# A change to a kernel

A Trainium2 kernel in raw Bass. Each change is traced through the code before it is run; then its result is given, and at the end why.

## The inputs

From the reference program:

~~~python
kernel_name = 'mk_conv_preact_d4_conv_nhwc128_r2_e324a9'
~~~

The reference program's inputs, by name, type and shape:

~~~text
x: float32 [1, 256, 256, 64]
L0_conv_mask: float32 [1, 256, 256]
L0_conv_norm_w: float32 [64]
L0_conv_norm_b: float32 [64]
L0_conv_w_left: float32 [64, 64]
L0_conv_w_right: float32 [64, 64]
L0_conv_w_lgate: float32 [64, 64]
L0_conv_w_rgate: float32 [64, 64]
L0_conv_w_ogate: float32 [64, 64]
L0_conv_onorm_w: float32 [64]
L0_conv_onorm_b: float32 [64]
L0_conv_w_out: float32 [64, 64]
L1_conv_norm_a: float32 [64]
L1_conv_norm_b: float32 [64]
L1_conv_Wl: float32 [64, 64]
L1_conv_bl: float32 [64]
L1_conv_Wr: float32 [64, 64]
L1_conv_br: float32 [64]
L1_conv_Wlg: float32 [64, 64]
L1_conv_blg: float32 [64]
L1_conv_Wrg: float32 [64, 64]
L1_conv_brg: float32 [64]
L1_conv_Wog: float32 [64, 64]
L1_conv_bog: float32 [64]
L1_conv_on_a: float32 [64]
L1_conv_on_b: float32 [64]
L1_conv_Wo: float32 [64, 64]
L1_conv_bo: float32 [64]
L2_conv_mask: float32 [1, 256, 256]
L2_conv_w_a_p: float32 [64, 64]
L2_conv_b_a_p: float32 [64]
L2_conv_w_a_g: float32 [64, 64]
L2_conv_b_a_g: float32 [64]
L2_conv_w_b_p: float32 [64, 64]
L2_conv_b_b_p: float32 [64]
L2_conv_w_b_g: float32 [64, 64]
L2_conv_b_b_g: float32 [64]
L2_conv_w_g: float32 [64, 64]
L2_conv_b_g: float32 [64]
L2_conv_w_z: float32 [64, 64]
L2_conv_b_z: float32 [64]
L2_conv_ln_in_scale: float32 [64]
L2_conv_ln_in_bias: float32 [64]
L2_conv_ln_out_scale: float32 [64]
L2_conv_ln_out_bias: float32 [64]
L3_conv_ln_in_g: float32 [64]
L3_conv_ln_in_b: float32 [64]
L3_conv_ln_out_g: float32 [64]
L3_conv_ln_out_b: float32 [64]
L3_conv_Wl: float32 [64, 64]
L3_conv_bl: float32 [64]
L3_conv_Wr: float32 [64, 64]
L3_conv_br: float32 [64]
L3_conv_Wo: float32 [64, 64]
L3_conv_bo: float32 [64]
L3_conv_Wlg: float32 [64, 64]
L3_conv_blg: float32 [64]
L3_conv_Wrg: float32 [64, 64]
L3_conv_brg: float32 [64]
L3_conv_Wog: float32 [64, 64]
L3_conv_bog: float32 [64]
~~~

## The kernel

This version passes the check below. Parts that the changes do not touch are left out, as marked.

~~~python
from contextlib import ExitStack
import concourse.bass as bass
from concourse import mybir
F32 = mybir.dt.float32
BF16 = mybir.dt.bfloat16
F16 = mybir.dt.float16
ALU = mybir.AluOpType
ACT = mybir.ActivationFunctionType
P = 128
N = 256
C = 64
HALF = 32
NT = N // P
BLK = 16
COLS = 2048
NCH = N * N // 2 // COLS
# ... lines 17 to 20 left out
TOKENS = N * N // 2
W_SCALE = 1024.0
CREDIT = 64
LAYERS = [
    dict(k_is_b=True, masked=True, low=True, left_a=True, gate_first=True, div=1.0),
    dict(k_is_b=False, masked=False, low=False, left_a=False, gate_first=True, div=float(N)),
    dict(k_is_b=True, masked=True, low=False, left_a=True, gate_first=False, div=1.0),
    dict(k_is_b=False, masked=False, low=False, left_a=True, gate_first=False, div=1.0),
# ... lines 29 to 49 left out
def build(nc, x_in, masks, consts, params, out):
    ctx = ExitStack()
    with ctx:
# ... lines 53 to 61 left out
        XHA = nc.dram_tensor("XHA", [4, C, NT, N // 2, P], F16).ap()
        OS = nc.dram_tensor("OS", [NT, N // 16, P, 2, 256], F32).ap()
        LR = sb("LR", [P, NT, C, N])
        LRb = LR[:, :, :, :].rearrange("p t c m -> p (t c m)").bitcast(BF16)[:, 0:NT * C * N] \
            .rearrange("p (t c m) -> p t c m", t=NT, c=C)
        flat = LR[:, :, :, :].rearrange("p t c m -> p (t c m)")
        class Arena:
            def __init__(self, at=0):
                self.at = at
            def take(self, cols):
                v = flat[:, self.at:self.at + cols]
                self.at += cols
                assert self.at <= NT * C * N
                return v
        kept0 = sb("kept0", [P, HALF * N])
# ... lines 77 to 79 left out
        squares = [sb(f"squares{i}", [P, 4 * N]) for i in range(2)]
        rings = [[sb(f"{name}s", [P, 2 * BANK])[:, :], square[:, :]] for name, square in zip(("sig", "msg"), squares)]
        sig, msg = ([v[:, i * 256:(i + 1) * 256].rearrange("p (c m) -> p c m", c=C) for v in ring for i in range(4)]
                    for ring in rings)
        sum1 = sb("sum1", [P, NT, 2 * N])
        sum2 = sb("sum2", [P, NT, 2 * N])
        mask_sb = sb("mask_sb", [P, NT, N])
# ... lines 87 to 94 left out
        squares_out = sb("squares_out", [P, COLS], BF16)
# ... lines 96 to 111 left out
        prep = sem("prep")
# ... lines 113 to 136 left out
        squares_ready = sem("squares_ready")
        summed = sem("summed")
        sums_cleared = sem("sums_cleared")
# ... lines 140 to 156 left out
        def advance(*counts):
            for sem_, n in counts:
                sem_.n += n
# ... lines 160 to 162 left out
        def load_parameters(sp, number):
            sp.dma_start(prms[number % 2][:, :], params[number]).then_inc(prep.s, 16)
            if LAYERS[number]["masked"]:
                sp.dma_start(mask_sb[:, :, :], masks[number // 2]).then_inc(prep.s, 16)
# ... lines 167 to 213 left out
        def fold(number):
            prm, vec, wog, unscale = prms[number % 2], vector_of(number), wogs[number % 2], unscales[number % 2]
            whigh, wlow = halves_of_w[number % 2]
            wout_c, bias_c, late = wout_cs[number % 2], bias_cs[number % 2], not LAYERS[number]["gate_first"]
# ... lines 218 to 266 left out
            def row(dve):
                if late:
                    dve.wait_ge(late_folded.s, late_folded.n + 1)
                    dve.tensor_copy(wout_c[:, :], centered_w).then_inc(late_folded.s, 1)
                    dve.tensor_tensor(bias_c, biased_w, vec(V_BO), ALU.add).then_inc(late_folded.s, 1)
# ... lines 272 to 294 left out
        def advance_fold(number):
            advance((weights, 16), (folded, 5))
            if not LAYERS[number]["gate_first"]:
                advance((folded, 1), (late_folded, 3))
# ... lines 299 to 312 left out
        with nc.Block() as block:
# ... lines 314 to 320 left out
            def _(act):
                act.dma_start(kst[:, :], consts).then_inc(prep.s, 16)
# ... lines 323 to 329 left out
        with nc.Block() as block:
            @block.sync
            def _(sp):
# ... lines 333 to 337 left out
                for h in range(2):
                    sp.wait_ge(enter_paired.s, enter_paired.n + NCH - 3 + h)
                    load_xt_chunk(sp, h, h, LAYERS[0]["k_is_b"])
            @block.tensor
            def _(pe):
# ... lines 343 to 351 left out
                pe.wait_ge(prep.s, prep.n + 48)
# ... lines 353 to 379 left out
            def _(dve):
# ... lines 381 to 391 left out
                def prepare_weights(t):
                    if t == 8:
                        dve.wait_ge(prep.s, prep.n + 48)
# ... lines 395 to 406 left out
        advance((prep, 48))
        advance_fold(0)
        advance(*((landed[h], 4 * NCH) for h in range(4)), (stored[0], 4 * NCH), (stored[1], 4 * NCH),
                (enter_paired, NCH), (enter_turned, 4 * NCH), (enter_copied, 4 * NCH), (enter_counted, 4 * NCH))
        def prepare(number, layer):
            mean, var = small[:, 0:1], small[:, 1:2]
            dev, second, logarithm, a, b, cb = (small[:, i:i + 1] for i in range(2, 8))
            from_sums, sum_of_x = number > 0, LAYERS[number - 1]["gate_first"]
            total, squared_total = small[:, 8:9], small[:, 9:10]
            with nc.Block() as block:
# ... lines 417 to 432 left out
                def _(dve):
                    if from_sums:
# ... lines 435 to 439 left out
                        if sum_of_x:
                            dve.tensor_scalar(mean, total, 1.0 / TOKENS, None, ALU.mult).then_inc(step.s, 1)
                            dve.tensor_scalar(dev, total, 1.0 / TOKENS, shift, ALU.mult, ALU.add) \
# ... lines 443 to 450 left out
                        dve.scalar_tensor_tensor(var, squared_total, 1.0 / TOKENS, second, ALU.mult, ALU.add) \
# ... lines 452 to 458 left out
                    dve.scalar_tensor_tensor(second, dev, dev, var, ALU.mult, ALU.add).then_inc(step.s, 1)
# ... lines 460 to 465 left out
            advance((step, 11))
            if from_sums:
                advance((summed_up, 5))
        def norm(block, number, layer):
            ar = Arena(6 * COLS)
            xa = xt_chunks
            high, low = ([ar.take(COLS // 2).bitcast(F16), v[:, :, :].rearrange("p t n -> p (t n)").bitcast(F16)]
                         for v in (sum1, sum2))
# ... lines 474 to 562 left out
            def _(dve):
                def scale(t):
                    dve.wait_ge(rooted.s, rooted.n + t + 1)
                    dve.wait_ge(lows_ready.s, lows_ready.n + t - 3)
                    dve.scalar_tensor_tensor(yc[t % 4], banks[t % 3][:, :], cb, rs[t % 3], ALU.add, ALU.mult).then_inc(normed.s, 1)
                def halve(t):
# ... lines 569 to 574 left out
                    dve.tensor_scalar(to, y, X_SCALE, None, ALU.add).then_inc(highs_ready.s, 1)
                    dve.wait_ge(highs_ready.s, highs_ready.n + t + 1)
                    dve.scalar_tensor_tensor(rest, y, X_SCALE, to, ALU.add, ALU.subtract).then_inc(lows_ready.s, 1)
# ... lines 578 to 584 left out
            advance(*((loaded[h], 32 * len(range(h, from_dram, 3))) for h in range(3)), (stored[2], 16 * (NCH - from_dram)), (stored[0], per * NCH // 2), (stored[1], per * NCH // 2),
# ... lines 586 to 588 left out
        def project(block, number, layer, half):
            k_is_b, masked = layer["k_is_b"], layer["masked"]
# ... lines 591 to 594 left out
            each = 2 if masked else 1
# ... lines 596 to 602 left out
            def _(sp):
                if half == 1:
                    sp.wait_ge(stored[1].s, stored[1].n)
                    sp.wait_ge(summed.s, summed.n)
# ... lines 607 to 618 left out
            def _(pe):
# ... lines 620 to 632 left out
                with pe.Fori(0, NCH // 4) as i:
                    for h in range(4):
                        pe.wait_ge(landed[h].s, landed[h].n + 32 * i + 32)
                        if masked:
# ... lines 637 to 645 left out
                        for two in range(2):
                            for q in (2 * two, 2 * two + 1):
# ... lines 648 to 652 left out
                            for q in (2 * two, 2 * two + 1):
# ... lines 654 to 660 left out
            def _(act):
                if half == 0:
                    act.preload_act_table_set("sigmoid_and_others")
                if masked:
                    with act.Fori(0, NCH // 4) as i:
                        for h in range(4):
                            for g in range(8):
                                group = 32 * i + 8 * h + g
                                act.wait_ge(projected.s, projected.n + group + 1)
                                if half == 1 and g >= 4:
                                    act.wait_ge(summed.s, summed.n)
# ... lines 672 to 677 left out
                else:
                    with act.Fori(0, NCH // 4) as i:
                        for h in range(4):
                            for q in range(4):
                                unit = 16 * i + 4 * h + q
                                act.wait_ge(projected.s, projected.n + unit + 1)
                                if half == 1 and q >= 2:
                                    act.wait_ge(summed.s, summed.n)
# ... lines 686 to 688 left out
            if masked:
                @block.gpsimd
                def _(pool):
                    with pool.Fori(0, NCH // 4) as i:
                        for h in range(4):
                            for g in by_pool:
# ... lines 695 to 697 left out
                                if half == 1 and g >= 4:
                                    pool.wait_ge(summed.s, summed.n)
# ... lines 700 to 704 left out
            def _(dve):
# ... lines 706 to 709 left out
                if masked:
# ... lines 711 to 741 left out
            advance(*((landed[h], 8 * NCH) for h in range(4)), (projected, 4 * each * NCH), (gates_ready, 4 * each * NCH),
                    (products_ready, 4 * each * NCH))
            if masked:
                advance((gates_masked, 6 * NCH), (gate_masked_v, 2 * NCH))
# ... lines 746 to 750 left out
        class Homes:
            def __init__(self, number):
                layer = LAYERS[number]
                low, end, gate_first = layer["low"], number == len(LAYERS) - 1, layer["gate_first"]
# ... lines 755 to 765 left out
        def kept(half, ut, low):
            if low:
                v = flat[:, (8 + 2 * ut) * COLS:(10 + 2 * ut) * COLS] if half == 0 else kept0[:, ut * 4096:(ut + 1) * 4096]
                return v.bitcast(BF16).rearrange("p (c j) -> p c j", j=N)
            return (kept0[:, :] if ut == 0 else flat[:, 0:HALF * N]).rearrange("p (c j) -> p c j", j=N)
# ... lines 771 to 792 left out
        def contract(block, number, layer):
# ... lines 794 to 798 left out
            more = number + 1 < len(LAYERS)
# ... lines 800 to 803 left out
            def _(pe):
                pe.wait_ge(products_ready.s, products_ready.n)
                for e, (piece, g) in enumerate(parts):
# ... lines 807 to 815 left out
                    for c in range(4):
                        ch = 16 * cq + 4 * g + c
                        for kt in range(NT):
                            last = pe.matmul(banks[e % 3][:, c * N:(c + 1) * N],
                                             src[:, kt, off_a + ch, ut * P:(ut + 1) * P],
                                             src[:, kt, off_b + ch, :], start=kt == 0, stop=kt == NT - 1)
                    last.then_inc(contracted.s, 1)
            @block.scalar
            def _(act):
                for e, (piece, g) in enumerate(parts):
                    if more and e == 6:
                        fold_act(act)
                    if piece >= 2 and g == 0:
                        act.wait_ge(stored[piece % 2].s, stored[piece % 2].n + 16)
                        act.wait_ge(summed.s, summed.n + 4 * 4 * (piece - 1))
                    act.wait_ge(contracted.s, contracted.n + e + 1)
                    act.activation(by_channel[piece % 2][:, 4 * g:4 * g + 4, :, :],
                                   banks[e % 3][:, :].rearrange("p (c v r) -> p c v r", c=4, r=16),
                                   ACT.Copy).then_inc(copied.s, 1)
                    act.wait_ge(copied.s, copied.n + e + 1)
                    if e >= 2:
                        act.wait_ge(summed.s, summed.n + 4 * (e - 1))
                    act.activation(squares[e % 2][:, :].rearrange("p (c v r) -> p c v r", c=4, r=16),
                                   by_channel[piece % 2][:, 4 * g:4 * g + 4, :, :],
                                   ACT.Square).then_inc(squares_ready.s, 1)
            @block.vector
            def _(dve):
                dve.wait_ge(stored[1].s, stored[1].n)
                dve.memset(sum1[:, :, :], 0.0).then_inc(sums_cleared.s, 1)
                dve.memset(sum2[:, :, :], 0.0).then_inc(sums_cleared.s, 1)
                dve.wait_ge(sums_cleared.s, sums_cleared.n + 2)
                if more:
                    dve.wait_ge(prep.s, prep.n + (32 if LAYERS[number + 1]["masked"] else 16))
                for e, (piece, g) in enumerate(parts):
                    ut = piece // 2
                    if more and e == 1:
                        fold_start(dve)
                    if more and e == 4:
                        fold_copy(dve)
                    if more and e == 6:
                        fold_greatest(dve)
                    if more and e == 8:
                        fold_row(dve)
                    if more and e == 10:
                        fold_rest(dve)
                    for two in range(2):
                        if two == 0:
                            dve.wait_ge(copied.s, copied.n + e + 1)
                        if e or two:
                            dve.wait_ge(summed.s, summed.n + 4 * e + 2 * two - 1)
                        dve.tensor_tensor(sum1[:, ut, :].rearrange("p (c v r) -> p c v r", c=2, r=16),
                                          sum1[:, ut, :].rearrange("p (c v r) -> p c v r", c=2, r=16),
                                          by_channel[piece % 2][:, 4 * g + 2 * two:4 * g + 2 * two + 2, :, :],
                                          ALU.add).then_inc(summed.s, 1)
                        if two == 0:
                            dve.wait_ge(squares_ready.s, squares_ready.n + e + 1)
                        if e or two:
                            dve.wait_ge(summed.s, summed.n + 4 * e + 2 * two)
                        dve.tensor_tensor(sum2[:, ut, :], sum2[:, ut, :],
                                          squares[e % 2][:, 2 * two * N:2 * (two + 1) * N],
                                          ALU.add).then_inc(summed.s, 1)
            @block.sync
            def _(sp):
                if more:
                    load_parameters(sp, number + 1)
                for piece in range(4):
                    ut, cq = divmod(piece, 2)
                    if piece == 3:
                        sp.wait_ge(stored[0].s, stored[0].n + 32)
                        sp.wait_ge(summed.s, summed.n + 4 * 4 * 3)
                        for h in range(2):
                            load_xh_chunk(sp, h, h, layer["k_is_b"])
                    sp.wait_ge(copied.s, copied.n + 4 * (piece + 1))
                    sp.dma_start(OS[ut, :, :, cq, :].rearrange("v p f -> p v f"),
                                 hold[piece % 2].rearrange("p (v f) -> p v f", v=16)) \
                        .then_inc(stored[piece % 2].s, 16)
                sp.wait_ge(stored[0].s, stored[0].n + 32)
            advance((contracted, 16), (copied, 16), (squares_ready, 16), (summed, 64), (stored[0], 32), (stored[1], 32),
                    (sums_cleared, 2))
            if more:
                advance((prep, 32 if LAYERS[number + 1]["masked"] else 16))
# ... lines 897 to 902 stand in the diff
                fold_project, fold_turn, fold_spread, fold_act, fold_start, fold_copy, fold_greatest, fold_row, fold_rest = \
                    fold(number + 1)
            def result(e):
                ut, g = parts[e]
                return keep[ut][:, 4 * g:4 * g + 4, :]
            def by_channels(v):
                return v.rearrange("p (c j) -> p c j", j=N)
            @block.tensor
            def _(pe):
                def sum_channels(e):
                    ut, g = parts[e]
                    if e % 2 == 0:
                        pe.wait_ge(copied.s, copied.n + e // 2 + 1)
                    else:
                        pe.wait_ge(copied_v.s, copied_v.n + e // 2 + 1)
                    for two in range(2):
                        last = pe.matmul(by_channels(bank(4 + ut)), ident_low[:, :], result(e)[:, 2 * two:2 * two + 2, :],
                                         start=(g, two) == (0, 0), stop=(g, two) == (7, 1))
                    last.then_inc(channel_sums.s, 1)
                pe.wait_ge(products_ready.s, products_ready.n)
                for e, (ut, g) in enumerate(parts):
                    if half == 0 and e == 4:
                        fold_project(pe)
                    if half == 0 and e == 7:
                        fold_turn(pe)
                    if half == 0 and e == 9:
                        fold_spread(pe)
                    if e >= 2 and e % 2 == 0:
                        pe.wait_ge(copied.s, copied.n + e // 2)
                    elif e >= 2:
                        pe.wait_ge(copied_v.s, copied_v.n + e // 2)
                    for c in range(4):
                        for kt in range(NT):
                            last = pe.matmul(banks[e % 2][:, c * N:(c + 1) * N],
                                             LRb[:, kt, 4 * g + c, ut * P:(ut + 1) * P],
                                             LRb[:, kt, HALF + 4 * g + c, :], start=kt == 0, stop=kt == NT - 1)
                    last.then_inc(contracted.s, 1)
                    if e >= 1:
                        sum_channels(e - 1)
                sum_channels(15)
            @block.scalar
            def _(act):
                act.preload_act_table_set("natural_log_exp_and_others")
                for e, (ut, g) in enumerate(parts):
                    if half == 0 and e == 6:
                        fold_act(act)
                    if half == 1 and e == 11:
                        root(act, 0)
                        act.preload_act_table_set("sigmoid_and_others")
                    if e % 2 == 0:
                        act.wait_ge(contracted.s, contracted.n + e + 1)
                        act.activation(result(e), by_channels(banks[0][:, :]), ACT.Copy).then_inc(copied.s, 1)
                        act.wait_ge(copied.s, copied.n + e // 2 + 1)
# ... lines 956 to 962 stand in the diff
                def copy(e):
                    dve.wait_ge(contracted.s, contracted.n + e + 1)
                    dve.tensor_copy(result(e), by_channels(banks[1][:, :])).then_inc(copied_v.s, 1)
# ... lines 966 to 977 stand in the diff
                        dve.tensor_copy(sum1[:, ut, :], bank(4 + ut)).then_inc(sums_taken.s, 1)
                    else:
                        dve.tensor_tensor(sum1[:, ut, :], bank(4 + ut), sum1[:, ut, :], ALU.add) \
# ... lines 981 to 988 stand in the diff
                for e in range(17):
                    if half == 0 and e == 1:
                        fold_start(dve)
                    if half == 0 and e == 4:
                        fold_copy(dve)
                    if half == 0 and e == 6:
                        fold_greatest(dve)
                    if half == 0 and e == 8:
                        fold_row(dve)
                    if half == 0 and e == 10:
                        fold_rest(dve)
                    if e % 2:
# ... lines 1001 to 1010 stand in the diff
                        dve.wait_ge(moment.s, moment.n + 3)
                        normalize_chunk(dve, layer, homes, 0)
                    if half == 1 and e == 13:
                        dve.wait_ge(mean_off.s, mean_off.n + 2)
                        dve.wait_ge(moment.s, moment.n + 8)
# ... lines 1016 to 1021 stand in the diff
                    load_parameters(sp, number + 1)
                    sp.wait_ge(contracted.s, contracted.n + 1)
                    for h in range(4):
                        load_xh_chunk(sp, h, h, layer["k_is_b"])
                else:
                    sp.wait_ge(contracted.s, contracted.n + 8)
                    load_xh(sp, layer, homes, 0)
                    load_xt(sp, homes, 0)
                    load_xt(sp, homes, 1)
                    sp.wait_ge(contracted.s, contracted.n + 16)
                    for c in range(1, len(homes.xh)):
                        load_xh(sp, layer, homes, c)
# ... lines 1034 to 1042 stand in the diff
            off_a, off_b = (0, HALF) if layer["left_a"] else (HALF, 0)
            keep = [kept(1, ut, False) for ut in range(2)]
            parts = [(ut, g) for ut in range(2) for g in range(8)]
            @block.tensor
            def _(pe):
                pe.wait_ge(products_ready.s, products_ready.n)
                for e, (ut, g) in enumerate(parts):
                    if e >= 3:
                        pe.wait_ge(copied.s, copied.n + e - 2)
                    for c in range(4):
                        for kt in range(NT):
                            last = pe.matmul(banks[e % 3][:, c * N:(c + 1) * N],
                                             src[:, kt, off_a + 4 * g + c, ut * P:(ut + 1) * P],
                                             src[:, kt, off_b + 4 * g + c, :], start=kt == 0, stop=kt == NT - 1)
                    last.then_inc(contracted.s, 1)
            @block.scalar
            def _(act):
                act.preload_act_table_set("natural_log_exp_and_others")
                for e, (ut, g) in enumerate(parts):
                    if e == 11:
                        root(act, 0)
                        act.preload_act_table_set("sigmoid_and_others")
                    act.wait_ge(contracted.s, contracted.n + (e + 1 if ut == 0 else e // 2 * 2 + 2))
                    act.activation(keep[ut][:, 4 * g:4 * g + 4, :], banks[e % 3][:, :].rearrange("p (c j) -> p c j", c=4),
                                   ACT.Copy).then_inc(copied.s, 1)
                    act.wait_ge(copied.s, copied.n + e + 1)
                    if e >= 2:
                        act.wait_ge(summed.s, summed.n + 4 * (e - 1))
                    act.activation(squares[e % 2][:, :].rearrange("p (c j) -> p c j", c=4),
                                   keep[ut][:, 4 * g:4 * g + 4, :], ACT.Square).then_inc(squares_ready.s, 1)
            @block.vector
            def _(dve):
                dve.memset(epso[:, :], EPS * layer["div"] ** 2)
                for e, (ut, g) in enumerate(parts):
                    if e == 9:
                        dve.wait_ge(summed.s, summed.n + 36)
                        moments(dve, 0)
                    if e == 12:
                        dve.wait_ge(moment.s, moment.n + (3 if layer["gate_first"] else 8))
                        normalize_chunk(dve, layer, homes, 0)
                    if e == 13 and layer["gate_first"]:
                        dve.wait_ge(mean_off.s, mean_off.n + 2)
                        dve.wait_ge(moment.s, moment.n + 8)
                        v = wide(homes.nrm[0])
                        dve.tensor_tensor(v, v, token(sum2, 0, C), ALU.mult).then_inc(normalized.s, 1)
                    for two in range(2):
                        if two == 0:
                            dve.wait_ge(copied.s, copied.n + e + 1)
                        if e or two:
                            dve.wait_ge(summed.s, summed.n + 4 * e + 2 * two - 1)
                        dve.tensor_tensor(sum1[:, ut, :].rearrange("p (c j) -> p c j", c=2),
                                          sum1[:, ut, :].rearrange("p (c j) -> p c j", c=2),
                                          keep[ut][:, 4 * g + 2 * two:4 * g + 2 * two + 2, :],
                                          ALU.add).then_inc(summed.s, 1)
                        if two == 0:
                            dve.wait_ge(squares_ready.s, squares_ready.n + e + 1)
                        if e or two:
                            dve.wait_ge(summed.s, summed.n + 4 * e + 2 * two)
                        dve.tensor_tensor(sum2[:, ut, :], sum2[:, ut, :],
                                          squares[e % 2][:, 2 * two * N:2 * (two + 1) * N],
                                          ALU.add).then_inc(summed.s, 1)
            @block.sync
            def _(sp):
                for h in range(2):
                    sp.wait_ge(stored[h].s, stored[h].n)
                sp.wait_ge(contracted.s, contracted.n + 10)
                load_os(sp, layer, homes, 0)
                load_os(sp, layer, homes, 1)
                load_xh(sp, layer, homes, 0)
                load_xt(sp, homes, 0)
                sp.wait_ge(contracted.s, contracted.n + 12)
                load_xh(sp, layer, homes, 1)
                load_xt(sp, homes, 1)
                sp.wait_ge(contracted.s, contracted.n + 14)
                load_os(sp, layer, homes, 2)
                load_os(sp, layer, homes, 3)
                if len(homes.xt) > 2:
                    load_xt(sp, homes, 2)
                sp.wait_ge(contracted.s, contracted.n + 16)
                for c in range(2, len(homes.xh)):
# ... lines 1123 to 1125 left out
            advance((contracted, 16), (copied, 16), (squares_ready, 16), (summed, 64))
        def moments_on_gpsimd(pool):
            s1, t1, s2 = sum1[:, 1, 0:N], sum1[:, 1, N:2 * N], sum2[:, 1, 0:N]
            n = moment.n + 8
            pool.wait_ge(summed.s, summed.n)
            pool.wait_ge(sums_taken.s, sums_taken.n)
            pool.tensor_tensor(s1, s1, t1, ALU.add).then_inc(moment.s, 1)
            pool.tensor_tensor(s2, s2, sum2[:, 1, N:2 * N], ALU.add).then_inc(moment.s, 1)
# ... lines 1134 to 1143 left out
        def moments(dve, ut):
            s1, t1, s2 = sum1[:, ut, 0:N], sum1[:, ut, N:2 * N], sum2[:, ut, 0:N]
            n = moment.n + 8 * ut
            dve.tensor_tensor(s1, s1, t1, ALU.add).then_inc(moment.s, 1)
            dve.tensor_tensor(s2, s2, sum2[:, ut, N:2 * N], ALU.add).then_inc(moment.s, 1)
# ... lines 1149 to 1156 left out
        def root(act, ut, made=6):
            s2, log = sum2[:, ut, 0:N], sum2[:, ut, N:2 * N]
# ... lines 1159 to 1163 left out
        def token(t, c, channels):
            ut, vb = at(c)
            v = t[:, ut, 0:N].rearrange("p (s v) -> p s v", s=2)[:, :, 16 * vb:16 * vb + 16]
# ... lines 1167 to 1169 left out
        def normalize_chunk(dve, layer, homes, c):
            ut, vb = at(c)
            by, op, done = (sum1, ALU.subtract, mean_off) if layer["gate_first"] else (sum2, ALU.mult, normalized)
# ... lines 1173 to 1181 left out
        def finish(block, number, layer):
            low, gate_first, end, homes = layer["low"], layer["gate_first"], number == len(LAYERS) - 1, Homes(number)
# ... lines 1184 to 1202 left out
            def _(sp):
# ... lines 1204 to 1231 left out
                if not end:
# ... lines 1233 to 1235 left out
                    for h in range(2):
                        load_xt_chunk(sp, h, h, LAYERS[number + 1]["k_is_b"])
# ... lines 1238 to 1289 left out
            def _(act):
# ... lines 1291 to 1310 left out
                def square(t):
                    c, q = divmod(t, 4)
                    if c == NCH - 1:
                        act.wait_ge(x_ready.s, x_ready.n + t + 1)
                        act.wait_ge(stats_taken.s, stats_taken.n + c + q)
                        act.activation(pair_cols(squares_out[:, :], q), pair_cols(x_of(c), q), ACT.Square, bias=shift,
                                       accum_out=stats[:, c + q, 1:2]).then_inc(stats_taken.s, 1)
                    elif q == 3:
                        act.wait_ge(x_ready.s, x_ready.n + t + 1)
                        act.wait_ge(stats_taken.s, stats_taken.n + c)
                        act.activation(squares_out[:, :], x_of(c), ACT.Square, bias=shift,
                                       accum_out=stats[:, c, 1:2]).then_inc(stats_taken.s, 1)
                def second_root(t):
# ... lines 1324 to 1327 left out
                    if t == 2:
                        act.wait_ge(summed.s, summed.n)
# ... lines 1330 to 1334 left out
            def _(pool):
                def normalize(k):
# ... lines 1337 to 1340 left out
                    pool.tensor_tensor(v, v, token(sum2, c, C), ALU.mult).then_inc(normalized.s, 1)
                def add(t):
# ... lines 1343 to 1348 left out
                    pool.tensor_tensor(by_b(x_of(c), q) if end else by_token_cols(x_of(c), q),
                                       by_token(gated[t % 4]), by_token_cols(xi[c % len(xi)], q),
                                       ALU.add).then_inc(x_ready.s, 1)
# ... lines 1352 to 1356 left out
                else:
                    unrolled(tiles, (second_moments, 0), (add, 0))
            @block.vector
            def _(dve):
# ... lines 1361 to 1376 left out
                def add(t):
# ... lines 1378 to 1381 left out
                    dve.scalar_tensor_tensor(pair_cols(x_of(c), q), tall(bank(4 + t % 2)), vec(V_BO),
                                             pair_cols(x_of(c), q), ALU.add, ALU.add,
                                             accum_out=stats[:, t, 0:1]).then_inc(x_ready.s, 1)
                def gate_late(t):
# ... lines 1386 to 1388 left out
                    dve.scalar_tensor_tensor(gated[t % 4], bank(4 + t % 2), bias_c, og[t % 4],
                                             ALU.add, ALU.mult,
                                             accum_out=None if end else stats[:, t, 0:1]).then_inc(gated_ready.s, 1)
                dve.wait_ge(summed.s, summed.n)
                if gate_first:
                    unrolled(tiles, (gate, GL), (add, AL), (normalize, 0))
                else:
                    unrolled(tiles, (normalize, 0), (gate_late, GL))
            for h in range(4):
                advance((landed[h], 0 if low else 4 * NCH), (loaded_xh[h], 8 * NCH), (loaded_xt[h], 4 * NCH),
                        (stored[h], 4 * NCH))
            advance((turned, 4 * NCH), (gate_projected, 4 * NCH), (out_projected, 4 * NCH), (scaled, 4 * NCH),
                    (gate_ready, 4 * NCH), (gated_ready, 4 * NCH), (x_ready, 4 * NCH), (moment, 8 + MOMENTS),
                    (normalized, NCH if gate_first else 2 * NCH))
            if gate_first:
                advance((mean_off, 2 * NCH))
            if end:
                advance((turned_back, 4 * NCH), (tokens_ready, 4 * NCH))
            else:
                advance((stats_taken, NCH + 3))
        for number, layer in enumerate(LAYERS):
# ... lines 1410 to 1460 left out
def kernel(**inputs):
# ... lines 1462 to 1482 left out
    masks = np.stack([np.ascontiguousarray(m[0].T.reshape(NT, P, N).transpose(1, 0, 2))
# ... lines 1484 to 1490 left out
~~~

## The check

Each version is built for the chip and then run in the instruction-level simulator with its race detector on. The run must end, and the outputs must be finite and agree with the reference within bounds. A version can fail by a data race, a semaphore race, a deadlock, NaN or inf, wrong values, a read of memory that it has not written, or a refusal by the build. The simulator fills memory that was never written with NaN and refuses most reads of bytes that still belong to an earlier tile.

## Change 1, to the kernel above

~~~diff
--- before.py
+++ after.py
@@ -897,6 +897,7 @@
                 advance_fold(number + 1)
         def contract_low(block, number, layer, half):
             homes = Homes(number)
+            summing = [sum2[:, :, :].rearrange("p t n -> p (t n)"), squares_out[:, :].bitcast(F32)]
             keep = [kept(half, ut, True) for ut in range(2)]
             parts = [(ut, g) for ut in range(2) for g in range(8)]
             if half == 0:
@@ -956,7 +957,7 @@
                     else:
                         act.wait_ge(copied_v.s, copied_v.n + e // 2 + 1)
                     if e >= 2:
-                        act.wait_ge(summed.s, summed.n + 2 * (e - 1))
+                        act.wait_ge(summed.s, summed.n + (e - 1) + (1 if half == 1 and e > 10 else 0))
                     act.activation(by_channels(squares[e % 2][:, :]), result(e), ACT.Square).then_inc(squares_ready.s, 1)
             @block.vector
             def _(dve):
@@ -966,12 +967,13 @@
                 def add_squares(e):
                     ut = parts[e][0]
                     dve.wait_ge(squares_ready.s, squares_ready.n + e + 1)
-                    for two in range(2):
-                        if e or two:
-                            dve.wait_ge(summed.s, summed.n + 2 * e + two)
-                        dve.tensor_tensor(sum2[:, ut, :], sum2[:, ut, :],
-                                          squares[e % 2][:, 2 * two * N:2 * (two + 1) * N],
-                                          ALU.add).then_inc(summed.s, 1)
+                    if e:
+                        dve.wait_ge(summed.s, summed.n + e + (1 if half == 1 and e > 8 else 0))
+                    dve.tensor_tensor(summing[ut], summing[ut], squares[e % 2][:, :], ALU.add).then_inc(summed.s, 1)
+                def pair_up(ut):
+                    dve.wait_ge(summed.s, summed.n + 9 * ut + 8)
+                    dve.tensor_tensor(sum2[:, ut, :], summing[ut][:, 0:2 * N], summing[ut][:, 2 * N:4 * N],
+                                      ALU.add).then_inc(summed.s, 1)
                 def take_sums(ut):
                     dve.wait_ge(channel_sums.s, channel_sums.n + 8 * ut + 8)
                     if half == 0:
@@ -981,8 +983,9 @@
                             .then_inc(sums_taken.s, 1)
                 if half == 0:
                     dve.wait_ge(stored[1].s, stored[1].n)
-                    dve.memset(sum2[:, :, :], 0.0).then_inc(sums_cleared.s, 1)
-                    dve.wait_ge(sums_cleared.s, sums_cleared.n + 1)
+                    for ut in range(2):
+                        dve.memset(summing[ut], 0.0).then_inc(sums_cleared.s, 1)
+                    dve.wait_ge(sums_cleared.s, sums_cleared.n + 2)
                     dve.wait_ge(prep.s, prep.n + (32 if LAYERS[number + 1]["masked"] else 16))
                 else:
                     dve.memset(epso[:, :], EPS * layer["div"] ** 2)
@@ -1001,10 +1004,12 @@
                         copy(e)
                     if e > 0:
                         add_squares(e - 1)
+                    if half == 1 and e == 8:
+                        pair_up(0)
                     if e == 9:
                         take_sums(0)
                         if half == 1:
-                            dve.wait_ge(summed.s, summed.n + 18)
+                            dve.wait_ge(summed.s, summed.n + 9)
                             dve.wait_ge(sums_taken.s, sums_taken.n + 1)
                             moments(dve, 0)
                     if half == 1 and e == 12:
@@ -1016,6 +1021,8 @@
                         v = wide(homes.nrm[0])
                         dve.tensor_tensor(v, v, token(sum2, 0, C), ALU.mult).then_inc(normalized.s, 1)
                 take_sums(1)
+                if half == 1:
+                    pair_up(1)
             @block.sync
             def _(sp):
                 if half == 0:
@@ -1034,9 +1041,9 @@
                     for c in range(2, len(homes.xt)):
                         load_xt(sp, homes, c)
             advance((contracted, 16), (copied, 8), (copied_v, 8), (channel_sums, 16), (sums_taken, 2),
-                    (squares_ready, 16), (summed, 32))
+                    (squares_ready, 16), (summed, 16 if half == 0 else 18))
             if half == 0:
-                advance((sums_cleared, 1), (prep, 32 if LAYERS[number + 1]["masked"] else 16))
+                advance((sums_cleared, 2), (prep, 32 if LAYERS[number + 1]["masked"] else 16))
                 advance_fold(number + 1)
         def contract_kept(block, number, layer):
             homes, src = Homes(number), LR
~~~

### Trace

1. The diff, hunk by hunk.
 - `summing` is new: entry 0 is all of `sum2` (2·512 = 1024 fp32 columns), entry 1 is `squares_out` (2048 bf16 columns) bitcast to 1024 fp32 columns.
 - The ACT wait before `Square` changes from 2(e−1) to (e−1), plus 1 if `half == 1 and e > 10`. It guards `squares[e % 2]`.
 - `add_squares` becomes one 1024-wide add, with one `summed` increment. Its own wait is e, plus 1 in half 1 for e > 8. `pair_up(ut)` is new.
 - Half 0 clears both accumulators, with `sums_cleared` going to 2.
 - `pair_up(0)` is called at e == 8 in half 1, and the `moments` wait goes from 18 to 9.
 - `pair_up(1)` is called after `take_sums(1)`.
 - The advances change: `summed` 16 or 18, `sums_cleared` 2.

2. Operands. `squares[i]` is [P, 4*N] = 1024 columns, and both `summing` entries are [P, 1024], so the add has equal shapes. `sum2[:, ut, :]` has 512 columns, which equals each half used in `pair_up`. All operands are fp32 in SBUF on VectorE. A row of `squares_out` is 4096 bytes, exactly 1024 fp32. No allocation grows. This closes on `squares_out = sb("squares_out", [P, COLS], BF16)`.

3. First reads. In half 0, `dve.memset(summing[ut], 0.0)` runs for both entries, and `dve.wait_ge(sums_cleared.s, sums_cleared.n + 2)` precedes the loop. Both accumulators are therefore zero before e = 0, and the advance of 2 matches. Half 1 does not clear; it continues the sums of half 0.

4. Does anything write `squares_out` between the halves? The printed writers are the `square` activations in `finish`, which is a separate phase. The bodies that would show other aliases, and the layer loop that calls the phases, are left out. No printed line conflicts, so this gives no finding.

5. Increments of `summed` on VectorE in half 1, counted from `summed.n`. Trip e of the DVE loop calls `add_squares(e - 1)`.
 - Trip 1: `add_squares(0)` brings the count to 1.
 - Trip 4: `add_squares(3)` brings it to 4.
 - Trip 8: `add_squares(7)` brings it to 8, then `pair_up(0)` waits for 9·0 + 8 = 8 and brings it to 9.
 - Trip 9: `copy(9)`, then `add_squares(8)` waits for 8 + 0 = 8 and brings it to 10.
 - Trip 10: `add_squares(9)` waits for 9 + 1 = 10 and brings it to 11.
 - Trip 16: `add_squares(15)` waits for 16 and brings it to 17.
 - Tail: `pair_up(1)` waits for 9 + 8 = 17 and brings it to 18.
 The advance of 18 agrees. Half 0 has sixteen adds and an advance of 16. No DVE wait asks for an increment issued later, so DVE does not block itself.

6. Is `add_squares(8)` unsafe with a wait of only 8, one short of `pair_up(0)`? It touches `summing[1]` and `squares[0]`, while `pair_up(0)` touches only `sum2`. There is no overlap. From e = 9 on, each wait covers the preceding add into `squares_out`. The Trainium skill's VectorE page says a same-engine read after write needs a semaphore; these waits supply it.

7. Does `pair_up` damage its inputs? `pair_up(0)` writes columns 0 to 511 of `sum2` and reads the same columns as its first input, at identical positions. Its second input is columns 512 to 1023. `pair_up(1)` overwrites columns 512 to 1023, after waiting for 17, which lies past `pair_up(0)` at 9. The old partial sums there have been consumed by then. `moments(dve, 0)` waits for 9, the count `pair_up(0)` makes, and reads only ut 0. Could `add_squares(8)` supply that ninth count instead? ScalarE and VectorE queues are strict FIFO per the skill, and `pair_up(0)` is issued ahead of it. The token reads printed for chunk 0 come after the `moment` waits. `moments_on_gpsimd` waits for the whole advanced `summed`, thus for `pair_up(1)`.

8. The ACT wait: `act.wait_ge(summed.s, summed.n + (e - 1) + (1 if half == 1 and e > 10 else 0))`. Square e overwrites `squares[e % 2]`, last read by `add_squares(e - 2)`, so the wait must cover that add.
 - Half 0, any e: `add_squares(e-2)` makes count e−1. Covered.
 - Half 1, e = 2: needs 1, waits for 1. Covered.
 - Half 1, e = 9: needs `add_squares(7)`, count 8, waits for 8. Covered.
 - Half 1, e = 10: needs `add_squares(8)`, count 10. The condition `e > 10` is false, so the wait is 9. Count 9 is `pair_up(0)`.
 - Half 1, e = 11: needs `add_squares(9)`, count 11, waits for 10 + 1 = 11. Covered.
 - Half 1, e = 15: needs `add_squares(13)`, count 15, waits for 15. Covered.
 Only e = 10 is short by one.

9. Does another path order `add_squares(8)` before Square 10? The last ACT waits before it are these.
 - At e = 9, `act.wait_ge(copied_v.s, copied_v.n + e // 2 + 1)` asks for 5, which is `copy(9)`. On DVE, `copy(9)` stands before `add_squares(8)` in the same trip, so it proves nothing about that add.
 - At e = 10, `act.wait_ge(contracted.s, contracted.n + e + 1)` asks for 11. PE's tenth part waits for `copied.n + 5`, an ACT count, and earlier for `copied_v.n + 4`. Neither comes after `add_squares(8)`. `sum_channels(9)`, which waits for `copy(9)`, is issued after that matmul.
 - `act.wait_ge(copied.s, ...)` is ACT's own count.
 - `root(act, 0)` comes at e == 11, too late to help.
 No printed wait gives the order.

10. The conflict is therefore concrete: in half 1, ACT's `Square` for e = 10 writes all 1024 columns of `squares[0]`, while DVE's `add_squares(8)` reads the same 1024 columns as its second input. ACT runs Square 9 and Copy 10 in between, so DVE may usually finish first in time. That is luck of durations, not order, and the engines are unsynchronized apart from semaphores.

11. Could it be a semaphore fault or a hang first? All `summed` increments in this phase come from DVE in one queue, and every awaited count is reached, so neither appears. Values would be right when the timing happens to favour DVE. The unordered pair is thus what a race detector meets.

12. Weighing: shapes, clears, totals and `pair_up` dependencies close. The one fault is the threshold `e > 10` on ACT, one trip late against `pair_up(0)` at count 9. It leaves a write-after-read on `squares[0]` unordered on every schedule of a layer that runs `contract_low` half 1. The forecast is a data race; the residual doubt is whether the detector credits an increment that happened to arrive before the wait.

Verdict before the run: it fails with a data race (chance of passing: 8 in 100).

### Result

The version failed with a data race.

~~~text
RaceCondition: Single-core race (core 0)
WRITE(squares0) without proper synchronization with prior op READ(squares0) which is DVE instruction #585, but this WRITE is only synchronized with DVE instructions through #584.
Prior Instruction I-5675 : DVE TensorTensor wait:S[summed]>=88 out=[dt.float32@squares_out_set:[[1024, 128], [1, 1024]]] in=[dt.float32@squares_out_set:[[1024, 128], [1, 1024]], dt.float32@squares0_set:[[1024, 128], [1, 1024]]] op=AluOpType.add  update:S[summed]++1
Current Instruction I-5610 : ACT Activation wait:S[summed]>=89 out=[dt.float32@squares0_set:[[1024, 128], [1, 1024]]] in=[dt.bfloat16@kept0_set+10240:[[16384, 128], [1, 1024]], 0, 1, 0] func=ActivationFunctionType.Square  update:S[squares_ready]++1
~~~

## Trying a fix

Steps 8 to 10 found this. The ACT line's `summed` >=89 is base 80 plus 9, which reaches only `pair_up(0)`; the DVE line's >=88 belongs to `add_squares(8)`, whose count is 90. Square 10 needs 90. The other late threshold, `e > 8` in `add_squares`, is moved to include 8.

~~~diff
--- before.py
+++ after.py
@@ -958,5 +958,5 @@
                         act.wait_ge(copied_v.s, copied_v.n + e // 2 + 1)
                     if e >= 2:
-                        act.wait_ge(summed.s, summed.n + (e - 1) + (1 if half == 1 and e > 10 else 0))
+                        act.wait_ge(summed.s, summed.n + (e - 1) + (1 if half == 1 and e > 9 else 0))
                     act.activation(by_channels(squares[e % 2][:, :]), result(e), ACT.Square).then_inc(squares_ready.s, 1)
             @block.vector
@@ -969,5 +969,5 @@
                     dve.wait_ge(squares_ready.s, squares_ready.n + e + 1)
                     if e:
-                        dve.wait_ge(summed.s, summed.n + e + (1 if half == 1 and e > 8 else 0))
+                        dve.wait_ge(summed.s, summed.n + e + (1 if half == 1 and e > 7 else 0))
                     dve.tensor_tensor(summing[ut], summing[ut], squares[e % 2][:, :], ALU.add).then_inc(summed.s, 1)
                 def pair_up(ut):
~~~

Square 10 now waits for 10, the count of `add_squares(8)`; Square 9 still waits for 8. `add_squares(8)` waits for 9, which `pair_up(0)` has already been issued to supply, so the count waited for in front of `moments` cannot be taken from a later add. No total changes and no wait looks forward. The remaining risk is an unprinted use of `squares_out` or a later fault hidden by the first. Chance of passing: 91 in 100.

The patched version passed the check.

The pass agrees with the reading that the ACT threshold closes the reported race; the patched version was not run on a chip. The code shows that this hunk cures the fault: the DVE hunk alone would leave Square 10 waiting for 9, one short of `add_squares(8)`. The cause's "other late threshold" is wrong for `e > 8`: as step 6 shows, `add_squares(8)` touches nothing that `pair_up(0)` writes. Moving it to `e > 7` adds order that no shared bytes ask for. The count waited for in front of `moments` did not need it either: VectorE's queue is FIFO and `pair_up(0)` stands first in it, as step 7 says. No run tested the DVE hunk alone.

## Why change 1 failed

The deciding rule comes from the code and the message: a write into a reused buffer must be ordered after the last read of it, here by a wait on `summed` that reaches the count of that read's add. Before the change, each add of squares made two increments, and the ACT wait `summed.n + 2 * (e - 1)` covered both at every trip. The Trainium skill's architecture page calls unsynchronized concurrent access to one memory a real hazard, so a chip could sum overwritten squares. That was not run.

The trace in hindsight. The forecast was right, and steps 8 to 10 decided it. Step 4 rested on left-out lines for other uses of `squares_out`, and step 7 assumed that `moments_on_gpsimd` is called after `summed` has been advanced. The pass of the patched version bears out both for the simulator. The message settles the doubt in step 12: the detector did not credit the add to a wait one count short.

To carry over. When an added instruction puts an extra increment into a counted semaphore, recompute every threshold from the first trip after it, on every engine that waits on that semaphore. The producer's own wait and the buffer-reuse wait can need the step up at different trips: here from add index 9 on DVE and from square index 10 on ACT.
